# A change to a kernel

A Trainium2 kernel in raw Bass. Each change is traced through the code before it is run; then its result is given, and at the end why.

## The inputs

From the reference program:

~~~python
kernel_name = 'mk_macaron_d1_jaxref_r8_57b42b'
~~~

The reference program's inputs, by name, type and shape:

~~~text
L0_attn_x: float32 [32, 256, 128]
L0_attn_W_qk: float32 [128, 256]
L0_attn_b_qk: float32 [256]
L0_attn_W_v: float32 [128, 256]
L0_attn_b_v: float32 [256]
L0_attn_W_g: float32 [128, 256]
L0_attn_b_g: float32 [256]
L0_attn_W_o: float32 [256, 128]
L0_attn_b_o: float32 [128]
L0_ffn_Wfc_s: float32 [128, 512]
L0_ffn_bfc_s: float32 [512]
L0_ffn_Wproj_s: float32 [512, 128]
L0_ffn_bproj_s: float32 [128]
L0_ffn_Wr: float32 [128, 8]
L0_ffn_Wfc: float32 [8, 128, 512]
L0_ffn_bfc: float32 [8, 512]
L0_ffn_Wproj: float32 [8, 512, 128]
L0_ffn_bproj: float32 [8, 128]
~~~

## The kernel

This version passes the check below. Parts that the changes do not touch are left out, as marked.

~~~python
import math
from contextlib import ExitStack
import numpy as np
import concourse.bass as bass
from concourse import mybir
F32 = mybir.dt.float32
F32R = mybir.dt.float32r
U32 = mybir.dt.uint32
I32 = mybir.dt.int32
ALU = mybir.AluOpType
ACT = mybir.ActivationFunctionType
AX = mybir.AxisListType
ds = bass.ds
P = 128
SEQ = 256
TB = SEQ // P
HEADS, KD, VD = 16, 8, 16
VB = HEADS * VD
HID = 512
NE = 8
EX = NE + 1
JOB = 512
SUB = JOB // P
CH = HID // P
TOKENS = 32 * SEQ
SEQS = TOKENS // SEQ
BLOCKS = TOKENS // P
HALF = BLOCKS // 2
TILES = TOKENS // JOB
GRAIN = JOB // 2
MOST = TOKENS // 2 // GRAIN
PAIR_JOBS = NE // 2
HALF_JOBS = -(-(TOKENS // GRAIN + NE - 1) // 2)
ENTRIES = HALF_JOBS + PAIR_JOBS
JOBS = 2 * HALF_JOBS
LN_EPS = 1e-5
RMS_EPS = float(np.finfo(np.float32).eps)
DENOM_LO, DENOM_HI = 1.0, 50000.0
UP_RING, G_RING = 3, 8
PAIRS = HEADS // 2
QUADS, A_RING = HEADS // 4, 2
ROUTE, PLACE = 12, 42
HALF_TILES = TILES // 2
UP_SETS, STAGES = 3, 3
TURN_AT, SPLIT_AT, COUNT_AT, PLACE_AT = 1, 4, 15, 17
ROUTING_STEPS = {12: 4, 13: 5, 14: 5, 16: 1, 18: 12, 19: 12, 20: 12}
SHARED_FIRST = (16, 13)
CAUSAL = 3 * P
ROW = 2 * HID
C_ID, C_BEFORE, C_IOTA = 0, P, 2 * P
C_LOWER = C_IOTA + NE
C_FULL = C_LOWER + NE * NE
C_EVEN = C_FULL + MOST
C_ENTRY = C_EVEN + PAIR_JOBS
C_END = C_ENTRY + 2 * ENTRIES
def job_order():
    shared = [("shared", t) for t in range(TILES)]
    pairs, whole = ([[("routed", HALF_JOBS * half + k) for k in ks] for half in range(2)]
                    for ks in (range(PAIR_JOBS), range(PAIR_JOBS, HALF_JOBS)))
    routed_order = []
    for half in range(2):
        for i, pair in enumerate(pairs[half]):
            routed_order += [pair] + whole[half][3 * i:3 * i + 3]
        routed_order += whole[half][3 * PAIR_JOBS:]
    assert sorted(routed_order) == sorted(pairs[0] + whole[0] + pairs[1] + whole[1])
    jobs, routed_before, shared_before, sets_before = [], 0, 0, 0
    for layer in range(2):
        order = shared[:SHARED_FIRST[layer]] + routed_order + shared[SHARED_FIRST[layer]:]
        for at, (kind, k) in enumerate(order):
            routed = kind == "routed"
            pair = routed and k % HALF_JOBS < PAIR_JOBS
            sets = range(sets_before, sets_before + (2 if pair else 1 if routed else 0))
            entry = ENTRIES * (k // HALF_JOBS) + (2 * (k % HALF_JOBS) if pair else k % HALF_JOBS + PAIR_JOBS)
            jobs.append({"n": len(jobs), "layer": layer, "routed": routed, "k": k, "half": k // HALF_JOBS if routed else None,
                         "first": at == 0, "last": at == len(order) - 1, "ordinal": routed_before if routed else shared_before,
                         "pair": pair, "sets": sets, "entry": entry})
            routed_before += routed
            shared_before += not routed
            sets_before += len(sets)
    return jobs
def set_users(jobs):
    return {s: (job, i) for job in jobs for i, s in enumerate(job["sets"])}
def down_schedule(jobs):
    users, slots, last = set_users(jobs), {}, -1
    for s, (job, i) in sorted(users.items()):
        free = users[s - 2][0]["n"] + 2 if s >= 2 else 0
        at = min(max(job["n"], free, last + (i > 0)), job["n"] + 1)
        assert at >= free
        slots.setdefault(at, []).append(s)
        last = at
    return slots
def ffn_programs(nc, m):
    sb, pb, sem = m["placed"]("ffn", m["region"]), m["bank"], m["sem"]
    jobs = job_order()
    of_layer = [[job for job in jobs if job["layer"] == layer] for layer in range(2)]
    routed_jobs = [job for job in jobs if job["routed"]]
    users, down_slots = set_users(jobs), down_schedule(jobs)
    x, w_hi, w_lo, ident = m["x"], m["w_hi"], m["w_lo"], m["ident"][:]
    slot, gate, ring, wr, biases = m["slot"], m["gate"], m["ring"], m["wr"], m["biases"]
    eps, half_neg, euler, egap = m["eps"], m["half_neg"], m["euler"], m["egap"]
    xn = sb("xn", [P, BLOCKS, P])
    again = m["placed"]("ffn_again", m["region"])
    w_up = [again("w_up2", [P, 2, HID], F32R)]
    w_down = [sb("w_down0", [P, 2, HID], F32R), again("w_down1", [P, 2, HID], F32R)]
    big_odd = again("big1", [P, 4 * JOB])
    w_up = [sb(f"w_up{i}", [P, 2, HID], F32R) for i in range(2)] + w_up
    big_even = m["placed"]("ffn_big", m["region"] + 4 * (BLOCKS * P + 6 * HID))("big0", [P, 4 * JOB])
    h = [sb(f"h{i}", [P, 2 * JOB]) for i in range(4)]
    const, ones = sb("const", [P, C_END]), sb("ones", [P, P])
    before = const[:, C_BEFORE:C_BEFORE + P]
    xf = [sb(f"xf{i}", [P, JOB]) for i in range(2)]
    xj = [sb(f"xj{i}", [P, SUB, P]) for i in range(2)]
    stats = [sb(f"stats{i}", [P, SUB, 6]) for i in range(2)]
    mv = [sb(f"mv{i}", [P, SUB, 2]) for i in range(2)]
    veps, rstd = sb("veps", [P, SUB]), [sb(f"rstd{i}", [P, SUB]) for i in range(2)]
    mv1, veps1, rstd1, shifted = sb("mv1", [P, HALF, 2]), *(sb(n, [P, HALF]) for n in ("veps1", "rstd1", "shifted"))
    logits = sb("logits", [P, HALF, NE])
    gap, egap1 = sb("gap", [P, BLOCKS]), sb("egap1", [P, BLOCKS])
    best = [sb(f"best{i}", [P, HALF]) for i in range(2)]
    number, total, counts = sb("number", [P, HALF]), sb("total", [P, NE]), sb("counts", [P, NE])
    parts_of, start, end = (sb(n, [P, 2, NE]) for n in ("parts_of", "start", "end"))
    first_slot, whole_slots, shift = (sb(n, [P, NE]) for n in ("first_slot", "whole_slots", "shift"))
    pairs, above = sb("pairs", [P, 2, NE, NE]), sb("above", [P, PAIR_JOBS])
    pad, over, slot_f = sb("pad", [P, 1]), sb("over", [P, ENTRIES]), sb("slot_f", [P, BLOCKS])
    expert, table = sb("expert", [P, ENTRIES]), sb("table", [P, 2 * ENTRIES], I32)
    x_hi, x_lo = sb("x_hi", [P, JOB], F32R), sb("x_lo", [P, JOB], F32R)
    h_hi = [sb(f"h_hi{i}", [P, 2 * JOB], F32R) for i in range(2)]
    h_lo = [sb(f"h_lo{i}", [P, 2 * JOB], F32R) for i in range(2)]
    bias_up = [sb(f"bias_up{i}", [P, CH]) for i in range(UP_SETS)]
    bias_down = [sb(f"bias_down{i}", [P, 1]) for i in range(2)]
    y_sb, y_rows = xf[0], sb("y_rows", [P, SUB, P])
    staging = m["placed"]("ffn_stage", m["region"] + 4 * BLOCKS * P)
    stage = [staging(f"stage{i}", [P, ROW])[:] for i in range(STAGES)]
    up_ps = [pb(i) for i in range(UP_RING)]
    y_ps, t_ps, b_ps = pb(3), pb(4), pb(5)
    turn_ps, r_ps = pb(6), pb(7)
    logits_ps, counts_ps, total_ps = r_ps[:, 0:HALF * NE], r_ps[0:BLOCKS, HALF * NE:HALF * NE + NE], r_ps[:, HALF * NE + NE:HALF * NE + 2 * NE]
    loaded_x = [sem(f"loaded_x{i}") for i in range(3)]
    loaded_small, loaded_const = sem("loaded_small"), sem("loaded_const")
    loaded_w = [sem(f"loaded_w{i}") for i in range(STAGES)]
    w_hi_done, w_lo_done = sem("w_hi_done"), sem("w_lo_done")
    cleared, stored, preset = [sem(f"cleared{i}") for i in range(2)], sem("stored"), sem("preset")
    var_eps1, rstd1_done, shift_done = sem("var_eps1"), sem("rstd1_done"), sem("shift_done")
    stats_step, var_eps, rstd_done, xn_done = sem("stats_step"), sem("var_eps"), sem("rstd_done"), sem("xn_done")
    xn_turned, xf_done, logits_done = sem("xn_turned"), sem("xf_done"), sem("logits_done")
    route, gap_done, egap_done, gate_step = sem("route"), sem("gap_done"), sem("egap_done"), sem("gate_step")
    counted, placed, totalled = sem("counted"), sem("placed"), sem("totalled")
    table_done, slots_done = sem("table_done"), sem("slots_done")
    x_loaded = [sem(f"x_loaded{i}") for i in range(2)]
    x_turned, x_hi_done, x_lo_done = sem("x_turned"), sem("x_hi_done"), sem("x_lo_done")
    up_ready, down_ready = [sem(f"up_ready{i}") for i in range(UP_SETS)], sem("down_ready")
    up_done, gelu_done, hi_done, lo_done = sem("up_done"), sem("gelu_done"), sem("hi_done"), sem("lo_done")
    down_half, y_taken, y_turned = sem("down_half"), sem("y_taken"), sem("y_turned")
    rows_done, y_stored, x_updated = sem("rows_done"), m["y_stored"], sem("x_updated")
    scattered, gathered, combined = [sem(f"scattered{i}") for i in range(2)], m["gathered"], sem("combined")
    STATS = 2 * SUB
    counted_here = {"updates": 0, "combined": 0}
    def rows_of(dram, job):
        at = SUB * (job["k"] % HALF_JOBS)
        return dram[job["half"]][:, at:at + SUB, :]
    def up_weights_at(s):
        return 48 * (s // UP_SETS + 1)
    def norms_over(layer):
        return {"scattered": 16 * BLOCKS * (layer + 1), "turned": JOBS * layer + TILES * layer + HALF_TILES}
    def gathers(layer, half):
        first = BLOCKS * (2 * layer + half)
        return range(first, first + BLOCKS)
    def block_and_choice(k):
        return k // BLOCKS % 2 * HALF + k % BLOCKS // 2, k % 2
    def sync_const(sp):
        sp.dma_start(const[:], m["const_dram"]).then_inc(loaded_const, 16)
    def sync_load(sp):
        sp.dma_start(x[:, 0:2 * SUB, :], m["x_dram"][:, 0:2 * SUB, :]).then_inc(loaded_x[0], 16)
        sp.dma_start(ident, m["ident_dram"]).then_inc(loaded_small, 16)
        sync_const(sp)
        for dst, src in ((wr[:], m["wr_dram"]), (biases[:], m["bias_dram"])):
            sp.dma_start(dst, src).then_inc(loaded_small, 16)
        sp.dma_start(x[:, 2 * SUB:HALF, :], m["x_dram"][:, 2 * SUB:HALF, :]).then_inc(loaded_x[1], 16)
        sync_weights(sp, 0)
        sp.dma_start(x[:, HALF:, :], m["x_dram"][:, HALF:, :]).then_inc(loaded_x[2], 16)
        sync_clear(sp, 0)
        for e in range(1, STAGES):
            sync_weights(sp, e)
        sync_clear(sp, 1)
        for e in range(STAGES, EX):
            sync_weights(sp, e)
        sp.wait_ge(w_lo_done, EX)
    def sync_weights(sp, e):
        if e >= STAGES:
            sp.wait_ge(w_lo_done, e - STAGES + 1)
        up, down = m["w_dram"][e]
        sp.dma_start(stage[e % STAGES][:, 0:HID], up).then_inc(loaded_w[e % STAGES], 16)
        sp.dma_start(stage[e % STAGES][:, HID:].rearrange("p (c n) -> p c n", c=CH), down).then_inc(loaded_w[e % STAGES], 16)
    def sync_clear(sp, half):
        if half == 0:
            sp.wait_ge(preset, 2)
        for t in range(HALF_JOBS):
            sp.dma_start(m["x_slots"][half][:, SUB * t:SUB * (t + 1), :], y_rows[:]).then_inc(cleared[half], 16)
    def load_job(sp, job):
        ordinal = job["ordinal"]
        if ordinal >= 2:
            sp.wait_ge(x_turned, routed_jobs[ordinal - 2]["n"] + 1)
        sp.wait_ge(scattered[job["half"]], 16 * BLOCKS * (job["layer"] + 1))
        sp.dma_start(xj[ordinal % 2][:], rows_of(m["x_slots"], job)).then_inc(x_loaded[ordinal % 2], 16)
    def place_up(sp, job):
        sp.wait_ge(table_done, 2 * job["layer"] + job["half"] + 1)
        for at, s in enumerate(job["sets"]):
            e = sp.value_load(table[0:1, job["entry"] + at:job["entry"] + at + 1], min_val=1, max_val=NE)
            if s >= UP_SETS:
                sp.wait_ge(gelu_done, CH * (users[s - UP_SETS][0]["n"] + 1))
            if s % UP_SETS == 2:
                sp.wait_ge(scattered[0], norms_over(job["layer"])["scattered"])
                sp.wait_ge(x_turned, norms_over(job["layer"])["turned"])
            for i, part in enumerate((w_hi, w_lo)):
                sp.dma_start(w_up[s % UP_SETS][:, i, :].bitcast(F32), part[:, ds(e, 1), 0:HID].squeeze(1).bitcast(F32))\
                  .then_inc(up_ready[s % UP_SETS], 16)
            sp.dma_start(bias_up[s % UP_SETS][:], biases[:, ds(e, 1), 0:CH].squeeze(1)).then_inc(up_ready[s % UP_SETS], 16)
    def sync_jobs(sp, layer):
        for job in of_layer[layer]:
            if job["routed"]:
                load_job(sp, job)
                place_up(sp, job)
    def sync_store(sp, half):
        for t in range(half * TILES // 2, (half + 1) * TILES // 2):
            sp.wait_ge(combined, gathers(1, half)[0] + 2 * SUB * (t - half * TILES // 2 + 1))
            sp.wait_ge(x_updated, TILES + t + 1)
            sp.dma_start(m["out_dram"][:, SUB * t:SUB * (t + 1), :], x[:, SUB * t:SUB * (t + 1), :]).then_inc(stored, 16)
    def sync_end(sp):
        sp.wait_ge(stored, 16 * TILES)
        for half in range(2):
            sp.wait_ge(cleared[half], 16 * HALF_JOBS)
        sp.wait_ge(y_stored, 16 * 2 * JOBS)
    def turn_rows(pe, layer, t):
        at = TILES * layer + t
        pe.wait_ge(xn_done, SUB * (at + 1))
        in_head = t < HALF_TILES
        back = 2 if in_head else 1
        if at >= back:
            pe.wait_ge(xf_done, at - back + 1)
        if t == HALF_TILES:
            pe.wait_ge(slots_done, 2 * layer + 1)
        bank = t_ps if in_head and t % 2 == 0 else turn_ps
        for j in range(SUB):
            last = pe.transpose(bank[:, j * P:(j + 1) * P], xn[:, SUB * t + j, :], ident)
        last.then_inc(xn_turned, 1)
    def score_rows(pe, layer, t):
        pe.wait_ge(xf_done, TILES * layer + t + 1)
        if t == HALF_TILES:
            pe.wait_ge(route, PLACE * 2 * layer + ROUTE + 3)
        for j in range(SUB):
            cols = slice((SUB * (t % HALF_TILES) + j) * NE, (SUB * (t % HALF_TILES) + j + 1) * NE)
            last = pe.matmul(logits_ps[:, cols], xf[t % 2 if t < HALF_TILES else 1][:, j * P:(j + 1) * P], wr[:], start=True, stop=True)
        last.then_inc(logits_done, 1)
    def count_rows(pe, q):
        chosen = chosen_of(q)
        pe.wait_ge(loaded_const, 16 * (q // 2 + 1))
        pe.wait_ge(route, PLACE * q + ROUTE)
        for e in range(NE):
            last = pe.matmul(counts_ps[:, e:e + 1], chosen[:, e, :], ones[:, 0:1], start=True, stop=True)
        last.then_inc(counted, 1)
    def place_rows(pe, q):
        chosen, ahead = chosen_of(q), ahead_of(q)
        pe.wait_ge(route, PLACE * q + ROUTE + 2)
        pe.matmul(total_ps, ones[0:BLOCKS, :], counts[0:BLOCKS, :], start=True, stop=True).then_inc(totalled, 1)
        pe.matmul(turn_ps, before, chosen.rearrange("p e c -> p (e c)"), start=True, stop=False)
        pe.matmul(turn_ps, ones[0:BLOCKS, :], ahead.rearrange("p e c -> p (e c)"), start=False, stop=True).then_inc(placed, 1)
    def tensor_route(pe, layer):
        if layer == 0:
            pe.wait_ge(loaded_small, 48)
        for t in range(HALF_TILES):
            turn_rows(pe, layer, t)
            if t:
                score_rows(pe, layer, t - 1)
        score_rows(pe, layer, HALF_TILES - 1)
        count_rows(pe, 2 * layer)
        place_rows(pe, 2 * layer)
    def tensor_between(pe, layer, i):
        t = HALF_TILES + i - TURN_AT
        if HALF_TILES <= t - 1 < TILES:
            score_rows(pe, layer, t - 1)
        if HALF_TILES <= t < TILES:
            turn_rows(pe, layer, t)
        if i == COUNT_AT:
            count_rows(pe, 2 * layer + 1)
        if i == PLACE_AT:
            place_rows(pe, 2 * layer + 1)
    def shares(job):
        return [slice(i * GRAIN, (i + 1) * GRAIN) for i in range(2)] if job["pair"] else [slice(0, JOB)]
    def tensor_jobs(pe, layer):
        def turn(job):
            if job["routed"]:
                pe.wait_ge(x_loaded[job["ordinal"] % 2], 16 * (job["ordinal"] // 2 + 1))
            else:
                pe.wait_ge(xn_done, SUB * (TILES * layer + job["k"] + 1))
            for j in range(SUB):
                rows = xj[job["ordinal"] % 2][:, j, :] if job["routed"] else xn[:, SUB * job["k"] + j, :]
                last = pe.transpose(t_ps[:, j * P:(j + 1) * P], rows, ident)
            last.then_inc(x_turned, 1)
        def up(job):
            n = job["n"]
            pe.wait_ge(x_lo_done, n + 1)
            for s in job["sets"]:
                pe.wait_ge(up_ready[s % UP_SETS], up_weights_at(s))
            weights = [(w_up[s % UP_SETS][:, 0, :], w_up[s % UP_SETS][:, 1, :]) for s in job["sets"]]\
                or [(w_hi[:, 0, 0:HID], w_lo[:, 0, 0:HID])]
            for c in range(CH):
                q = CH * n + c
                if q >= UP_RING:
                    pe.wait_ge(gelu_done, q if c == 0 else q - UP_RING + 1)
                for cols, parts in zip(shares(job), weights):
                    bank = up_ps[c % UP_RING][:, cols]
                    hi, lo = (part[:, c * P:(c + 1) * P] for part in parts)
                    pe.matmul(bank, hi, x_hi[:, cols], start=True, stop=False)
                    pe.matmul(bank, hi, x_lo[:, cols], start=False, stop=False)
                    last = pe.matmul(bank, lo, x_hi[:, cols], start=False, stop=True)
                last.then_inc(up_done, 1)
# ... lines 317 to 335 left out
        def back(job):
            pe.wait_ge(y_taken, job["n"] + 1)
            if not job["first"]:
                earlier = jobs[job["n"] - 1]
                pe.wait_ge(rows_done if earlier["routed"] else x_updated, earlier["ordinal"] + 1)
            for j in range(SUB):
                last = pe.transpose(b_ps[:, j * P:(j + 1) * P], y_sb[:, j * P:(j + 1) * P], ident)
            last.then_inc(y_turned, 1)
# ... lines 344 to 359 left out
    def take_turned(act, layer, t):
        at = TILES * layer + t
        act.wait_ge(xn_turned, at + 1)
        in_head = t < HALF_TILES
        back = 2 if in_head else 1
        if at >= back:
            act.wait_ge(logits_done, at - back + 1)
        act.activation(xf[t % 2 if in_head else 1][:], t_ps if in_head and t % 2 == 0 else turn_ps, ACT.Copy).then_inc(xf_done, 1)
    def round_weights(act, e):
        act.wait_ge(loaded_w[e % STAGES], 32 * (e // STAGES + 1))
        act.activation(w_hi[:, e, :], stage[e % STAGES], ACT.Copy).then_inc(w_hi_done, 1)
    def scalar_route(act, layer):
        if layer == 0:
            act.wait_ge(loaded_small, 48)
        for t in range(HALF_TILES):
            take_turned(act, layer, t)
            if layer == 0 and t == 3:
                round_weights(act, 0)
    def scalar_between(act, layer, i):
        t = HALF_TILES + i
        if t < TILES:
            act.wait_ge(shift_done, layer + 1)
            for j in range(SUB):
                n = SUB * t + j
                act.activation(xn[:, n, :], x[:, n, :], ACT.Identity, bias=shifted[:, n - HALF:n - HALF + 1],
                               scale=rstd1[:, n - HALF:n - HALF + 1]).then_inc(xn_done, 1)
        t = HALF_TILES + i - TURN_AT - 1
        if HALF_TILES <= t < TILES:
            take_turned(act, layer, t)
        if layer == 0 and 1 <= i - SPLIT_AT < EX:
            round_weights(act, i - SPLIT_AT)
    def scalar_jobs(act, layer):
        def take_x(job):
            n = job["n"]
            act.wait_ge(x_turned, n + 1)
            if n:
                act.wait_ge(up_done, CH * n)
            act.activation(x_hi[:], t_ps, ACT.Copy).then_inc(x_hi_done, 1)
        def place_down(s):
# ... lines 399 to 402 left out
            if s % 2:
                act.wait_ge(scattered[0], norms_over(layer)["scattered"])
                act.wait_ge(x_turned, norms_over(layer)["turned"])
            e = act.value_load(table[0:1, job["entry"] + at:job["entry"] + at + 1], min_val=1, max_val=NE)
            if s >= 2:
# ... lines 408 to 437 left out
        def take_rows(job):
            act.wait_ge(y_turned, job["n"] + 1)
            if job["ordinal"]:
                act.wait_ge(y_stored, 16 * job["ordinal"])
            else:
                for half in range(2):
                    act.wait_ge(cleared[half], 16 * HALF_JOBS)
            act.activation(y_rows[:].rearrange("p j c -> p (j c)"), b_ps, ACT.Copy).then_inc(rows_done, 1)
            act.wait_ge(rows_done, job["ordinal"] + 1)
            act.dma_start(rows_of(m["y_slots"], job), y_rows[:]).then_inc(y_stored, 16)
# ... lines 448 to 467 left out
    def vector_preset(dve):
        dve.memset(half_neg[:], -0.5)
        dve.memset(eps[:], LN_EPS)
        dve.memset(euler[:], float(np.e))
        dve.memset(y_rows[:], 0.0).then_inc(preset, 2)
        dve.wait_ge(loaded_small, 48)
    def chosen_of(q):
        return (big_odd if q % 2 else big_even)[:, 0:JOB].rearrange("p (e c) -> p e c", e=NE)
    def ahead_of(q):
        return (big_odd if q % 2 else big_even)[0:BLOCKS, JOB:2 * JOB].rearrange("p (e c) -> p e c", e=NE)
    def row_stats(dve, layer, t):
        at, scaled = TILES * layer + t, HALF_TILES * layer + t
        if layer == 0:
            dve.wait_ge(loaded_x[0 if t < 2 else 1 if t < HALF_TILES else 2], 16)
# ... lines 482 to 489 left out
    def split_weights(dve, e):
        dve.wait_ge(w_hi_done, e + 1)
        dve.tensor_tensor(w_lo[:, e, :], stage[e % STAGES], w_hi[:, e, :].bitcast(F32), ALU.subtract).then_inc(w_lo_done, 1)
    def vector_between(dve, layer, i, routing):
        if layer == 0 and 2 <= i - SPLIT_AT < EX + 1:
            split_weights(dve, i - SPLIT_AT - 1)
        for _ in range(ROUTING_STEPS.get(i, 0)):
            next(routing, None)
    def choose_and_place(dve, q):
# ... lines 499 to 509 left out
        if half:
            dve.wait_ge(scattered[0], norms_over(layer)["scattered"])
            dve.wait_ge(x_turned, norms_over(layer)["turned"])
            dve.wait_ge(slots_done, q)
        else:
            dve.memset(ones[:], 1.0)
            dve.wait_ge(loaded_const, 16 * (layer + 1))
        dve.wait_ge(logits_done, TILES * layer + HALF_TILES * (half + 1))
        dve.tensor_copy(logits[:].rearrange("p n e -> p (n e)"), logits_ps).then_inc(route, 1)
        yield
# ... lines 520 to 638 left out
    def vector_route(dve, layer):
# ... lines 640 to 649 left out
        for step, _ in enumerate(choose_and_place(dve, 2 * layer)):
            if step == ROUTE:
                for t in range(middle, TILES):
                    row_stats(dve, layer, t)
        dve.wait_ge(rstd1_done, layer + 1)
        dve.scalar_tensor_tensor(shifted[:], mv1[:, :, 0], -1.0, rstd1[:], ALU.mult, ALU.mult).then_inc(shift_done, 1)
    def normalise(dve, layer, t):
        dve.wait_ge(rstd_done, HALF_TILES * layer + t + 1)
        for j in range(SUB):
            dve.tensor_scalar(xn[:, SUB * t + j, :], x[:, SUB * t + j, :], mv[t % 2][:, j, 0:1], rstd[t % 2][:, j:j + 1],
                              ALU.subtract, ALU.mult).then_inc(xn_done, 1)
    def vector_gates(dve, q):
        rows = slice(q % 2 * HALF, (q % 2 + 1) * HALF)
        dve.wait_ge(egap_done, q + 1)
        dve.tensor_scalar(egap1[:, rows], egap[:, rows], 2.0, 2.0, ALU.mult, ALU.add).then_inc(gate_step, 1)
        dve.wait_ge(gate_step, 3 * q + 1)
        dve.reciprocal(gate[:, 0, rows], egap1[:, rows]).then_inc(gate_step, 1)
        dve.wait_ge(gate_step, 3 * q + 2)
        dve.tensor_tensor(gate[:, 1, rows], gate[:, 0, rows], egap[:, rows], ALU.mult).then_inc(gate_step, 1)
        dve.wait_ge(gate_step, 3 * q + 3)
    def combine(dve, k):
        n, choice = block_and_choice(k)
        dve.wait_ge(gathered[k % G_RING], 16 * (k // G_RING + 1))
        dve.wait_ge(x_updated, counted_here["updates"])
        if choice:
            dve.wait_ge(combined, k)
        dve.scalar_tensor_tensor(x[:, n, :], ring[:, k % G_RING, :], gate[:, choice, n:n + 1], x[:, n, :],
                                 ALU.mult, ALU.add).then_inc(combined, 1)
        counted_here["combined"] = k + 1
    def vector_jobs(dve, layer, meanwhile):
        def split_x(job):
            n = job["n"]
            dve.wait_ge(x_hi_done, n + 1)
            dve.tensor_tensor(x_lo[:], t_ps, x_hi[:].bitcast(F32), ALU.subtract).then_inc(x_lo_done, 1)
        def split_h(job, s):
            n = job["n"]
            buf = h[2 * (n % 2) + s]
            dve.wait_ge(gelu_done, CH * n + 2 * s + 2)
            if n:
                dve.wait_ge(down_half, 2 * n - 1 + s)
            dve.tensor_copy(h_hi[s][:], buf[:]).then_inc(hi_done, 1)
            dve.wait_ge(hi_done, 2 * n + s + 1)
            dve.tensor_tensor(h_lo[s][:], buf[:], h_hi[s][:].bitcast(F32), ALU.subtract).then_inc(lo_done, 1)
        def update(job):
            t = job["k"]
            dve.wait_ge(y_turned, job["n"] + 1)
            if counted_here["combined"]:
                dve.wait_ge(combined, counted_here["combined"])
            rows = x[:, SUB * t:SUB * (t + 1), :].rearrange("p j c -> p (j c)")
            dve.scalar_tensor_tensor(rows, b_ps, 0.5, rows, ALU.mult, ALU.add).then_inc(x_updated, 1)
            counted_here["updates"] += 1
        mine, routing = of_layer[layer], choose_and_place(dve, 2 * layer + 1)
        split_x(mine[0])
        for i, job in enumerate(mine):
            if i + 1 < len(mine):
                split_x(mine[i + 1])
            if i >= 2 and not mine[i - 2]["routed"]:
                update(mine[i - 2])
            split_h(job, 0)
            split_h(job, 1)
            vector_between(dve, layer, i, routing)
            meanwhile(i)
        for job in mine[-2:]:
            if not job["routed"]:
                update(job)
    def row_scale(pool, layer, t):
        at, scaled = TILES * layer + t, HALF_TILES * layer + t
        pool.wait_ge(stats_step, STATS * (at + 1))
        if scaled:
            pool.wait_ge(rstd_done, scaled)
        pool.tensor_tensor(veps[:], mv[t % 2][:, :, 1], eps[:], ALU.add).then_inc(var_eps, 1)
        pool.wait_ge(var_eps, scaled + 1)
        if at >= 2:
            pool.wait_ge(xn_done, SUB * (at - 1))
        pool.tensor_tensor(rstd[t % 2][:], veps[:], half_neg[:], ALU.pow).then_inc(rstd_done, 1)
    def pool_route(pool, layer):
        if layer == 0:
            pool.wait_ge(preset, 1)
        for t in range(HALF_TILES):
            row_scale(pool, layer, t)
        pool.wait_ge(stats_step, STATS * TILES * (layer + 1))
        if layer:
            pool.wait_ge(xn_done, SUB * TILES * layer)
        pool.tensor_tensor(veps1[:], mv1[:, :, 1], eps[:, 0:1].to_broadcast([P, HALF]), ALU.add).then_inc(var_eps1, 1)
        pool.wait_ge(var_eps1, layer + 1)
        pool.tensor_tensor(rstd1[:], veps1[:], half_neg[:, 0:1].to_broadcast([P, HALF]), ALU.pow).then_inc(rstd1_done, 1)
    def slots_of(half, k):
        col = half * BLOCKS + (k % 2) * HALF + k // 2
        return bass.IndirectOffsetOnAxis(ap=slot[:, col:col + 1], axis=0)
    def pool_scatter(pool, q):
        layer, half = q // 2, q % 2
        pool.wait_ge(slots_done, q + 1)
        pool.wait_ge(xn_done, SUB * (TILES * layer + HALF_TILES * (half + 1)))
        if layer == 0:
            pool.wait_ge(cleared[half], 16 * HALF_JOBS)
        for k in range(BLOCKS):
            pool.indirect_dma_start(m["x_slot_rows"][half], slots_of(half, k), xn[:, half * HALF + k // 2, :], None)\
                .then_inc(scattered[half], 16)
        rows = slice(half * HALF, (half + 1) * HALF)
        pool.wait_ge(gap_done, q + 1)
        pool.tensor_tensor(egap[:, rows], euler[:, rows], gap[:, rows], ALU.pow).then_inc(egap_done, 1)
    def pool_gather(pool, k):
        layer, half = k // (2 * BLOCKS), k // BLOCKS % 2
        pool.wait_ge(y_stored, 16 * (JOBS * layer + HALF_JOBS * (half + 1)))
        if k >= G_RING:
            pool.wait_ge(combined, k - G_RING + 1)
        pool.indirect_dma_start(ring[:, k % G_RING, :], None, m["y_slot_rows"][half], slots_of(half, k % BLOCKS))\
            .then_inc(gathered[k % G_RING], 16)
    return {"sync_const": sync_const, "sync_load": sync_load, "sync_jobs": sync_jobs, "sync_store": sync_store, "sync_end": sync_end,
            "tensor_route": tensor_route, "tensor_jobs": tensor_jobs, "scalar_route": scalar_route, "scalar_jobs": scalar_jobs,
            "vector_preset": vector_preset, "vector_route": vector_route, "vector_gates": vector_gates, "combine": combine,
            "vector_jobs": vector_jobs, "pool_route": pool_route, "pool_scatter": pool_scatter, "pool_gather": pool_gather,
            "gathers": gathers}
def retention_programs(nc, m):
    sb, pb = m["placed"]("ret", m["region"]), m["bank"]
    def sem(n):
        return m["sem"]("ret_" + n)
    seqs = SEQS
    x, ident = m["x"], m["ident"][:]
    parts = sb("parts", [P, 2, 2, SEQ], F32R)
    x_hi = [sb(f"x_hi{i}", [P, SEQ], F32R) for i in range(2)]
    x_lo = [sb(f"x_lo{i}", [P, SEQ], F32R) for i in range(2)]
    v = [sb(f"v{i}", [P, TB, PAIRS, 3, VD]) for i in range(2)]
    r_turned = sb("r_turned", [P, TB * VB])
    mask = sb("mask", [P, 2 * P])
    decay = sb("decay", [P, 2, SEQ])
    wqk_hi = sb("wqk_hi", [P, 2 * P], F32R)
    wqk_lo = sb("wqk_lo", [P, 2 * P], F32R)
    wvg_hi = sb("wvg_hi", [P, 2 * VB], F32R)
    wvg_lo = sb("wvg_lo", [P, 2 * VB], F32R)
    wo = sb("wo", [P, VB // P, P])
    bvg = sb("bvg", [P, 2 * VB])
    bo = sb("bo", [P, P])
    f = sb("f", [P, 2, SEQ])
    sums = sb("sums", [P, SEQ])
    bqk = sb("bqk", [P, 2])
    pick = sb("pick", [P, 32 + QUADS - 1])
    eps = sb("eps", [P, TB])
    half_neg = sb("half_neg", [P, TB])
    power = sb("power", [P, TB * HEADS])
    w_qk, w_vg = sums, f[:].rearrange("p k t -> p (k t)")
    xn = sb("xn", [P, TB, P])
    carrier = sb("carrier", [P, 1])
    stats = sb("stats", [P, TB, 6])
    mv = sb("mv", [P, TB, 2])
    veps = sb("veps", [P, TB])
    rstd = sb("rstd", [P, TB])
    qk = [sb(f"qk{i}", [P, QUADS, 2, SEQ], F32R) for i in range(2)]
    gates = [sb(f"gates{i}", [P, TB, VB]) for i in range(2)]
    masked = [sb(f"masked{i}", [P, 4, CAUSAL]) for i in range(QUADS)]
    absed = [sb(f"absed{i}", [P, 4, CAUSAL]) for i in range(A_RING)]
    r_sb = [sb(f"r_sb{i}", [P, TB * VB]) for i in range(2)]
    square = sb("square", [P, TB * VB])
    denom = sb("denom", [P, TB * HEADS])
    ssum = sb("ssum", [P, TB * HEADS])
    gated_t = square
    s_ps = pb(0, 4).rearrange("p (r i c) -> p r i c", r=2, i=2)
    r_ps, a_ps, t_ps = pb(4), pb(5), pb(6)
    p_ps = pb(7).rearrange("p (k t) -> p k t", k=2)
    loaded = sem("loaded")
    split_hi, split_lo, preset = sem("split_hi"), sem("split_lo"), sem("preset")
    stats_step, var_eps, rstd_done, xn_done = sem("stats_step"), sem("var_eps"), sem("rstd_done"), sem("xn_done")
    bias_added = sem("bias_added")
    xn_turned, x_hi_done, x_lo_done = sem("xn_turned"), sem("x_hi_done"), sem("x_lo_done")
    qk_projected, v_projected, g_projected = sem("qk_projected"), sem("v_projected"), sem("g_projected")
    f_done, hi_done, lo_done = sem("f_done"), sem("hi_done"), sem("lo_done")
    qk_spread, qk_loaded = sem("qk_spread"), sem("qk_loaded")
    v_done, g_done = sem("v_done"), sem("g_done")
    scored, mask_done, off_done, mixed = sem("scored"), sem("mask_done"), sem("off_done"), sem("mixed")
    abs_done, summed = sem("abs_done"), sem("summed")
    sums_taken, sums_turned = sem("sums_taken"), sem("sums_turned")
    r_evicted, r_back, r_taken, square_done = sem("r_evicted"), sem("r_back"), sem("r_taken"), sem("square_done")
    norm_step, root_done, r_gated, norm_applied = sem("norm_step"), sem("root_done"), sem("r_gated"), sem("norm_applied")
    gated_turned, gated_t_done, out_done, x_updated = sem("gated_turned"), sem("gated_t_done"), sem("out_done"), sem("x_updated")
    jobs_over = 16 * JOBS
    STATS, NORM = 2 * TB, 4
    def first(b):
        return b == 0
    def after(b, n):
        return b > n
    def before_end(b, n):
        return b < seqs - n
    def sync_load(sp):
        for dst, src in ((w_qk[:], m["w_qk_dram"]), (w_vg, m["w_vg_dram"]), (bqk[:], m["b_qk_dram"]),
                         (decay[:].rearrange("p k t -> p (k t)"), m["decay_dram"]),
                         (bvg[:], m["b_vg_dram"].partition_broadcast(P)), (mask[:], m["mask_dram"]),
                         (wo[:], m["w_o_dram"]), (bo[:], m["b_o_dram"].partition_broadcast(P))):
            sp.dma_start(dst, src).then_inc(loaded, 16)
    def sync(sp):
        def spread(b, par):
            sp.wait_ge(lo_done, b + 1)
            if not first(b):
                sp.wait_ge(qk_loaded, 16 * b)
            for copy in range(4):
                src = parts[:].bitcast(F32).rearrange("p k h t -> p (k h) t")
                of_q, of_k = copy // 2, 2 + copy % 2
                sp.dma_start(m["qk_copies"][:, copy], src[:, of_q:of_k + 1:of_k - of_q, :]).then_inc(qk_spread, 16)
            sp.wait_ge(qk_spread, 64 * (b + 1))
            if after(b, 1):
                sp.wait_ge(scored, PAIRS * (b - 1))
            sp.dma_start(qk[par][:].bitcast(F32).rearrange("p g k t -> p g (k t)"), m["qk_rows"]).then_inc(qk_loaded, 16)
        for b in range(seqs):
            spread(b, b % 2)
    def tensor(pe):
        def turn(b):
            pe.wait_ge(xn_done, TB * (b + 1))
            if isinstance(b, int) and b == 1:
                pe.wait_ge(g_done, 1)
            elif not first(b):
                pe.wait_ge(g_done, b - 1)
            for j in range(TB):
                last = pe.transpose(p_ps[:, 0, j * P:(j + 1) * P], xn[:, j, :], ident)
            last.then_inc(xn_turned, 1)
        def project_qk(b, par):
            pe.wait_ge(x_lo_done, b + 1)
            for k in range(2):
                cols = slice(k * P, (k + 1) * P)
                pe.matmul(p_ps[:, k, :], wqk_hi[:, cols], x_hi[par][:], start=True, stop=False)
                pe.matmul(p_ps[:, k, :], wqk_hi[:, cols], x_lo[par][:], start=False, stop=False)
                last = pe.matmul(p_ps[:, k, :], wqk_lo[:, cols], x_hi[par][:], start=False, stop=True)
            last.then_inc(qk_projected, 1)
        def project_rows(par, cols, done):
            for j in range(TB):
                hi, lo = (part[par][:, j * P:(j + 1) * P] for part in (x_hi, x_lo))
                pe.matmul(p_ps[:, j, :], hi, wvg_hi[:, cols], start=True, stop=False)
                pe.matmul(p_ps[:, j, :], hi, wvg_lo[:, cols], start=False, stop=False)
                last = pe.matmul(p_ps[:, j, :], lo, wvg_hi[:, cols], start=False, stop=True)
            last.then_inc(done, 1)
        def project_v(b, par):
            if first(b):
                pe.wait_ge(f_done, 1)
            elif before_end(b, 1):
                pe.wait_ge(f_done, b + 2)
            else:
                pe.wait_ge(g_done, b)
            project_rows(par, slice(0, VB), v_projected)
        def project_g(b, par):
            pe.wait_ge(v_done, b + 1)
            project_rows(par, slice(VB, 2 * VB), g_projected)
        def scores(b, par, p):
            if p == 0:
                pe.wait_ge(qk_loaded, 16 * (b + 1))
            if not first(b) or p >= 2:
                pe.wait_ge(off_done, PAIRS * b + p - 1)
            for block_of_k in (1, 0):
                for i in range(2):
                    g, j = (2 * p + i) // 4, (2 * p + i) % 4
                    rows = slice(32 * j, 32 * j + 32)
                    q, k = qk[par][rows, g, 0, block_of_k * P:SEQ], qk[par][rows, g, 1, block_of_k * P:(block_of_k + 1) * P]
                    out = s_ps[:, p % 2, i, P:SEQ] if block_of_k else s_ps[:, p % 2, i, SEQ:2 * SEQ]
                    last = pe.matmul(out, k, q, start=True, stop=True)
            last.then_inc(scored, 1)
        def mix(b, par, half, i):
            if i == 0:
                pe.wait_ge(off_done, PAIRS * b + 4 * half + 4)
                if half == 0:
                    pe.wait_ge(v_done, b + 1)
                    if not first(b):
                        pe.wait_ge(r_evicted, b)
            base = half * SEQ
            for j in range(TB):
                for quarter in range(4):
                    p = 4 * half + quarter
                    rows = slice(32 * quarter, 32 * quarter + 32)
                    values = v[par][:, j, p, i:i + 2, :].rearrange("p a d -> p (a d)")
                    scores_of = masked[p // 2][:, 2 * (p % 2) + i, :]
                    src = scores_of[:, 0:P] if j else scores_of[:, P:3 * P]
                    last = pe.matmul(r_ps[rows, base + j * P:base + SEQ], values, src,
                                     start=(i == 0 and j == 0), stop=(i == 1 and j == 1))
            if i == 1:
                last.then_inc(mixed, 1)
        def add_up(b, r):
            pe.wait_ge(abs_done, QUADS * b + r + 1)
            if r == 0 and not first(b):
                pe.wait_ge(sums_taken, b)
            one = pick[:, QUADS - 1 - r:QUADS - 1 - r + 32]
            for j in range(TB):
                for quarter in range(4):
                    rows = slice(32 * quarter, 32 * quarter + 32)
                    cols = slice(0, P) if j else slice(P, CAUSAL)
                    last = pe.matmul(a_ps[rows, j * P:SEQ], one, absed[r % A_RING][:, quarter, cols],
                                     start=(r == 0 and j == 0), stop=(r == QUADS - 1 and j == 1))
            last.then_inc(summed, 1)
        def turn_r(b):
            pe.wait_ge(r_evicted, b + 1)
            if after(b, 1):
                pe.wait_ge(x_updated, b - 1)
            for j in range(TB):
                for k in range(VB // P):
                    last = pe.transpose(t_ps[:, j * VB + k * P:j * VB + (k + 1) * P],
                                        r_turned[:, k * SEQ + j * P:k * SEQ + (j + 1) * P], ident)
            last.then_inc(r_back, 1)
        def turn_sums(b):
            pe.wait_ge(sums_taken, b + 1)
            pe.wait_ge(square_done, b + 1)
            for j in range(TB):
                last = pe.transpose(t_ps[:, j * P:(j + 1) * P], sums[:, j * P:(j + 1) * P], ident)
            last.then_inc(sums_turned, 1)
        def turn_gated(b, par):
            pe.wait_ge(norm_applied, b + 1)
            if before_end(b, 1):
                pe.wait_ge(norm_step, NORM * (b + 1) + 1)
            else:
                pe.wait_ge(x_updated, b)
            for j in range(TB):
                for k in range(VB // P):
                    last = pe.transpose(t_ps[:, k * SEQ + j * P:k * SEQ + (j + 1) * P],
                                        r_sb[par][:, j * VB + k * P:j * VB + (k + 1) * P], ident)
            last.then_inc(gated_turned, 1)
        def project_out(b):
            pe.wait_ge(gated_t_done, b + 1)
            for j in range(TB):
                for k in range(VB // P):
                    last = pe.matmul(t_ps[:, j * P:(j + 1) * P], gated_t[:, k * SEQ + j * P:k * SEQ + (j + 1) * P],
                                     wo[:, k, :], start=(k == 0), stop=(k == VB // P - 1))
            last.then_inc(out_done, 1)
        def sequence(b, par):
            for p in range(PAIRS):
                if p < PAIRS - 1:
                    scores(b, par, p + 1)
                elif before_end(b, 1):
                    scores(b + 1, 1 - par, 0)
                if p == 0:
                    if not first(b):
                        add_up(b - 1, 2)
                    if after(b, 2):
                        turn_gated(b - 3, 1 - par)
                if p == 1:
                    if before_end(b, 2):
                        turn(b + 2)
                    if not first(b):
                        mix(b - 1, 1 - par, 1, 0)
                if p == 2 and not first(b):
                    mix(b - 1, 1 - par, 1, 1)
                    add_up(b - 1, 3)
                if p == 3:
                    if after(b, 2):
                        project_out(b - 3)
                    if before_end(b, 2):
                        project_qk(b + 2, par)
                if p == 4:
                    add_up(b, 0)
                    if not first(b):
                        turn_r(b - 1)
                if p == 5:
                    if before_end(b, 1):
                        project_v(b + 1, 1 - par)
                    add_up(b, 1)
                if p == 6:
# ... lines 999 to 1029 left out
    def scalar_prepare(act):
        act.wait_ge(loaded, 128)
        act.activation(wqk_hi[:], w_qk[:], ACT.Copy).then_inc(split_hi, 1)
        act.activation(wvg_hi[:], w_vg, ACT.Copy).then_inc(split_hi, 1)
    def scalar(act):
        def take_x(b, par):
            act.wait_ge(xn_turned, b + 1)
            act.activation(x_hi[par][:], p_ps[:, 0, :], ACT.Copy).then_inc(x_hi_done, 1)
        def round_qk(b):
            act.wait_ge(f_done, b + 1)
            if not first(b):
                act.wait_ge(qk_spread, 64 * b)
            act.activation(parts[:, :, 0, :], f[:], ACT.Copy).then_inc(hi_done, 1)
        def take_off(b, p):
            act.wait_ge(mask_done, PAIRS * b + p + 1)
            heads = slice(2 * (p % 2), 2 * (p % 2) + 2)
            act.activation(masked[p // 2][:, heads, 2 * P:3 * P], s_ps[:, p % 2, :, 3 * P:4 * P], ACT.Copy).then_inc(off_done, 1)
        def magnitudes(b, q):
            act.wait_ge(off_done, PAIRS * b + 2 * q + 2)
            if not first(b) or q >= A_RING:
                act.wait_ge(summed, QUADS * b + q - A_RING + 1)
            act.activation(absed[q % A_RING][:], masked[q][:], ACT.Abs).then_inc(abs_done, 1)
        def evict_r(b):
            act.wait_ge(mixed, 2 * (b + 1))
            if not first(b):
                act.wait_ge(r_back, b)
            act.activation(r_turned[:], r_ps, ACT.Copy).then_inc(r_evicted, 1)
        def take_r(b, par):
            act.wait_ge(r_back, b + 1)
            if after(b, 1):
                act.wait_ge(gated_turned, b - 1)
            act.activation(r_sb[par][:], t_ps, ACT.Copy).then_inc(r_taken, 1)
            if after(b, 1):
                act.wait_ge(out_done, b - 1)
            act.activation(square[:], t_ps, ACT.Square).then_inc(square_done, 1)
        def take_sums(b):
            act.wait_ge(summed, QUADS * (b + 1))
            if not first(b):
                act.wait_ge(sums_turned, b)
            act.activation(sums[:], a_ps[:, 0:SEQ], ACT.Copy).then_inc(sums_taken, 1)
        def take_gated(b):
            act.wait_ge(gated_turned, b + 1)
            if before_end(b, 1):
                act.wait_ge(norm_step, NORM * (b + 1) + 3)
            act.activation(gated_t[:], t_ps, ACT.Copy).then_inc(gated_t_done, 1)
# ... lines 1075 to 1135 left out
        def prep_normalise(b):
            dve.wait_ge(rstd_done, b + 1)
            dve.wait_ge(stats_step, STATS * (b + 1))
            if not first(b):
                dve.wait_ge(xn_turned, b)
            for j in range(TB):
                dve.tensor_scalar(xn[:, j, :], x[:, ds(TB * b + j, 1), :].squeeze(1), mv[:, j, 0:1],
                                  rstd[:, j:j + 1], ALU.subtract, ALU.mult).then_inc(xn_done, 1)
        def split_x(b, par):
            dve.wait_ge(x_hi_done, b + 1)
            dve.tensor_tensor(x_lo[par][:], p_ps[:, 0, :], x_hi[par][:].bitcast(F32), ALU.subtract).then_inc(x_lo_done, 1)
        def fold_decay(b):
            dve.wait_ge(qk_projected, b + 1)
            if not first(b):
                dve.wait_ge(lo_done, b)
            for k in range(2):
                last = dve.scalar_tensor_tensor(f[:, k, :], p_ps[:, k, :], bqk[:, k:k + 1], decay[:, k, :], ALU.add, ALU.mult)
            last.then_inc(f_done, 1)
        def split_qk(b):
            dve.wait_ge(hi_done, b + 1)
            dve.tensor_tensor(parts[:, :, 1, :], f[:], parts[:, :, 0, :].bitcast(F32), ALU.subtract).then_inc(lo_done, 1)
        def take_v(b, par):
            dve.wait_ge(v_projected, b + 1)
            if after(b, 1):
                dve.wait_ge(mixed, 2 * (b - 1))
            pairs = "p (q i d) -> p q i d"
            for j in range(TB):
                last = dve.tensor_tensor(v[par][:, j, :, 0:3:2, :], p_ps[:, j, :].rearrange(pairs, q=PAIRS, i=2),
                                         bvg[:, 0:VB].rearrange(pairs, q=PAIRS, i=2), ALU.add)
            last.then_inc(v_done, 1)
        def take_g(b, par):
            dve.wait_ge(g_projected, b + 1)
            if after(b, 1):
                dve.wait_ge(r_gated, b - 1)
            dve.tensor_tensor(gates[par][:], p_ps, bvg[:, VB:2 * VB].unsqueeze(1).to_broadcast([P, TB, VB]), ALU.add)\
               .then_inc(g_done, 1)
        def apply_mask(b, p):
            dve.wait_ge(scored, PAIRS * b + p + 1)
            if not first(b):
                dve.wait_ge(mixed, 2 * (b - 1) + p // 4 + 1)
                dve.wait_ge(abs_done, QUADS * (b - 1) + p // 2 + 1)
            heads = slice(2 * (p % 2), 2 * (p % 2) + 2)
            dve.tensor_tensor(masked[p // 2][:, heads, 0:2 * P], s_ps[:, p % 2, :, P:3 * P],
                              mask[:].unsqueeze(1).to_broadcast([P, 2, 2 * P]), ALU.mult).then_inc(mask_done, 1)
# ... lines 1180 to 1189 left out
        def norm_power(b):
            base = NORM * b
            dve.wait_ge(norm_step, base + 2)
            dve.wait_ge(square_done, b + 1)
            if not first(b):
                dve.wait_ge(norm_applied, b)
            dve.tensor_reduce(ssum[:], square[:].rearrange("p (h d) -> p h d", d=VD), AX.X, ALU.add).then_inc(norm_step, 1)
            dve.wait_ge(norm_step, base + 3)
            dve.scalar_tensor_tensor(ssum[:], ssum[:], 1.0 / VD, denom[:], ALU.mult, ALU.add).then_inc(norm_step, 1)
        def norm_apply(b, par):
            wide = r_sb[par][:].rearrange("p (h d) -> p h d", d=VD)
            dve.wait_ge(r_gated, b + 1)
            dve.wait_ge(root_done, b + 1)
            dve.tensor_tensor(wide, wide, ssum[:].unsqueeze(2).to_broadcast([P, TB * HEADS, VD]), ALU.mult)\
               .then_inc(norm_applied, 1)
        def update(b):
            dve.wait_ge(out_done, b + 1)
            dve.wait_ge(bias_added, b + 1)
            rows = x[:, ds(TB * b, TB), :].rearrange("p j c -> p (j c)")
            dve.tensor_tensor(rows, t_ps[:, 0:SEQ], rows, ALU.add).then_inc(x_updated, 1)
# ... lines 1210 to 1261 left out
        def prep_rstd(b):
            pool.wait_ge(stats_step, STATS * (b + 1))
            if not first(b):
                pool.wait_ge(xn_done, TB * b)
            pool.tensor_tensor(veps[:], mv[:, :, 1], eps[:], ALU.add).then_inc(var_eps, 1)
            pool.wait_ge(var_eps, b + 1)
            pool.tensor_tensor(rstd[:], veps[:], half_neg[:], ALU.pow).then_inc(rstd_done, 1)
        def add_bias(b):
            pool.wait_ge(xn_done, TB * (b + 1))
            rows = x[:, ds(TB * b, TB), :]
            pool.tensor_tensor(rows, rows, bo[:].unsqueeze(1).to_broadcast([P, TB, P]), ALU.add).then_inc(bias_added, 1)
        def apply_gates(b, par):
            pool.wait_ge(r_taken, b + 1)
            pool.wait_ge(g_done, b + 1)
            flat = r_sb[par][:].rearrange("p (j c) -> p j c", j=TB)
            pool.tensor_tensor(flat, flat, gates[par][:], ALU.mult).then_inc(r_gated, 1)
        def root(b):
            pool.wait_ge(norm_step, NORM * (b + 1))
            pool.tensor_tensor(ssum[:], ssum[:], power[:], ALU.pow).then_inc(root_done, 1)
# ... lines 1281 to 1307 left out
def build(nc, x, const, mask, decay, w_qk, b_qk, w_vg, b_vg, w_o, b_o, wfc_s, wproj_s, wr, wfc, wproj, biases,
          x_slots, y_slots, qk_copies, out):
    ctx = ExitStack()
    with ctx:
        def sb(n, shape, dt=F32):
            return ctx.enter_context(nc.sbuf_tensor(n, shape, dt))
        def sem(n):
            return ctx.enter_context(nc.semaphore(n))
        psum = ctx.enter_context(nc.psum_tensor("psum", [P, 8, 512], F32))
        def bank(k, count=1):
            return psum[:, k:k + count, :].rearrange("p k c -> p (k c)")
        def placed(prefix, start):
            at = [start]
            def allocate(n, shape, dt=F32):
                t = nc.alloc_sbuf_tensor_at(f"{prefix}_{n}", shape, dt, offset=at[0])
                at[0] += -(-4 * math.prod(shape[1:]) // 32) * 32
                assert at[0] <= nc.sbuf_top, (prefix, n, at[0], nc.sbuf_top)
                return t
            return allocate
# ... lines 1327 to 1349 left out
        def spread(ks, i, start, each):
            return ks[max(0, (i - start) * each):max(0, (i - start + 1) * each)]
# ... lines 1352 to 1364 left out
        def _(pe):
            ffn["tensor_route"](pe, 0)
            ffn["tensor_jobs"](pe, 0)
            ret["tensor"](pe)
            ffn["tensor_route"](pe, 1)
            ffn["tensor_jobs"](pe, 1)
        @block.scalar
        def _(act):
            ffn["scalar_route"](act, 0)
            ffn["scalar_jobs"](act, 0)
            ret["scalar_prepare"](act)
            ret["scalar"](act)
            ffn["scalar_route"](act, 1)
            ffn["scalar_jobs"](act, 1)
        @block.vector
        def _(dve):
            def in_jobs(layer):
                first_gather = TILES + HALF_JOBS + 4
                last_gather = TILES + JOBS + 3
                def meanwhile(i):
                    i += TILES - SHARED_FIRST[layer]
                    if i == first_gather:
                        ffn["vector_gates"](dve, 2 * layer)
# ... lines 1388 to 1395 left out
            def in_retention(b, p):
                for k in spread(gathers(0, 1), 2 * b + p - 1, 0, 2) if p in (1, 2) else ():
                    ffn["combine"](dve, k)
# ... lines 1399 to 1410 left out
            def in_retention(b, place):
                for k in gathers(0, 1)[4 * (b + 1) + place:4 * (b + 1) + (4 if place == 2 else place + 1)]:
                    ffn["pool_gather"](pool, k)
# ... lines 1414 to 1427 left out
def causal_mask():
    tri = np.triu(np.ones((P, P)))
    return np.concatenate([tri, tri], axis=1).astype(np.float32)
def decay_factors():
    gamma = (1.0 - 2.0 ** (-5.0 - np.arange(HEADS)))[:, None]
    at = np.arange(SEQ)[None, :]
    scale = np.sqrt((1.0 - gamma ** (at + 1)) / (1.0 - gamma))
    both = np.stack([gamma ** (at - P) / scale, gamma ** (P - at)], axis=1)
    return np.repeat(both, KD, axis=0).reshape(P, 2 * SEQ).astype(np.float32)
# ... lines 1437 to 1450 left out
def kernel(L0_attn_x, L0_attn_W_qk, L0_attn_b_qk, L0_attn_W_v, L0_attn_b_v, L0_attn_W_g, L0_attn_b_g,
# ... lines 1452 to 1478 left out
    for name, a in arrays.items():
        a = np.ascontiguousarray(a)
        feeds[f"in_{name}"] = a
        args.append(nc.dram_tensor(f"in_{name}", a.shape, mybir.dt.from_np(a.dtype), kind="ExternalInput").ap())
    for name in ("x_slots", "y_slots"):
        args.append([nc.dram_tensor(f"{name}{half}", (HALF_JOBS * JOB, P), F32).ap() for half in range(2)])
    args.append(nc.dram_tensor("qk_copies", (4 * P, 2 * SEQ), F32).ap())
    args.append(nc.dram_tensor("out", feeds["in_x"].shape, F32, kind="ExternalOutput").ap())
# ... lines 1487 to 1490 left out
~~~

## The check

Each version is built for the chip and then run in the instruction-level simulator with its race detector on. The run must end, and the outputs must be finite and agree with the reference within bounds. A version can fail by a data race, a semaphore race, a deadlock, NaN or inf, wrong values, a read of memory that it has not written, or a refusal by the build. The simulator fills memory that was never written with NaN and refuses most reads of bytes that still belong to an earlier tile.

## Change 1, to the kernel above

~~~diff
--- before.py
+++ after.py
@@ -44,7 +44,7 @@
 UP_SETS, STAGES = 3, 3
 TURN_AT, SPLIT_AT, COUNT_AT, PLACE_AT = 1, 4, 15, 17
 ROUTING_STEPS = {12: 4, 13: 5, 14: 5, 16: 1, 18: 12, 19: 12, 20: 12}
-SHARED_FIRST = (16, 13)
+SHARED_FIRST = (13, 13)
 CAUSAL = 3 * P
 ROW = 2 * HID
 C_ID, C_BEFORE, C_IOTA = 0, P, 2 * P
~~~

### Trace

1. The diff has one hunk. `SHARED_FIRST = (16, 13)` becomes `(13, 13)`. `job_order` uses it for layer 0's order, and `in_jobs` uses it in `i += TILES - SHARED_FIRST[layer]`. No buffer, bank, shape or semaphore is declared differently. What moves is the job number `n` of layer 0's routed jobs and of shared tiles 13 to 15.

2. Constants: TILES = 8192/512 = 16, HALF_TILES = 8, HALF_JOBS = ceil(39/2) = 20, JOBS = 40, EX = 9, STAGES = 3. A layer has 56 jobs. Before, layer 0 had shared 0..15 at n = 0..15 and its first routed job (a pair, sets 0 and 1) at n = 16. Now shared 0..12 take n = 0..12, the first routed pair is n = 13, the 40 routed jobs run to n = 52, and shared 13..15 take 53..55.

3. Does the build assert in `down_schedule`? Set 0: at = 13. Set 1: max(13, 0, 14) = 14, within n+1. Set 2 belongs to job 14: free = 13+2 = 15, at = min(15, 15) = 15. This is the earlier sequence shifted by three. Between the layers there are 3+13 = 16 shared jobs, which only gives more room. `sorted(routed_order)` is unaffected. No assert fires here.

4. `meanwhile(i)` now adds 3 in layer 0, so `first_gather` = 16+20+4 = 40 is met at i = 37. Part of `in_jobs` is left out, so the rest is not judged. It comes far later than the places below.

5. Which work is tied to the job index in layer 0? `vector_between` runs `split_weights(dve, i - SPLIT_AT - 1)` for 2 <= i-4 < 10, so i = 6 gives e = 1, i = 11 gives e = 6, i = 12 gives e = 7 and i = 13 gives e = 8. Each adds 1 to `w_lo_done`. The call for e = 0 is in lines left out (`vector_route` is only partly printed). `split_weights` is the printed code's only incrementer of `w_lo_done`, and nine experts bring it to 9. The last is added at i = 13.

6. Who needs `w_lo_done` = 9? `sync_load` ends with `sp.wait_ge(w_lo_done, EX)`, that is 9. `sync_jobs`, with `load_job` and `place_up`, runs on the same SP queue. The SP block itself is left out of `build`, but `sync_load` brings in x and the weights that all routing depends on, so it precedes the routed loads. No routed load of layer 0 is therefore issued before `w_lo_done` reaches 9.

7. Does DVE reach i = 13 without a routed job? In `vector_jobs`, iteration i first runs `split_x(mine[i + 1])`, then `split_h(job, 0)`, `split_h(job, 1)`, then `vector_between`. First trip: i = 0 splits shared jobs 0 and 1. Middle trip: i = 11 runs `split_x(mine[12])`, shared tile 12, then `split_weights(6)`, leaving `w_lo_done` at 7 (e = 0..6). Trip i = 12 starts with `split_x(mine[13])`, where mine[13] is now the routed pair, n = 13, ordinal 0.

8. That call executes `dve.wait_ge(x_hi_done, 14)`. ACT increments it in `take_x` of job 13, after `act.wait_ge(x_turned, 14)`. PE's `turn` of job 13 takes the routed branch: `pe.wait_ge(x_loaded[0], 16)`. Only SP's `load_job` increments `x_loaded[0]`, behind `sp.wait_ge(w_lo_done, 9)`.

9. Can `w_lo_done` get from 7 to 9 otherwise? It needs e = 7 at the end of trip 12 and e = 8 at the end of trip 13, both behind the blocked wait on DVE's own instruction stream. ACT's `round_weights` only raises `w_hi_done`. The ring is therefore DVE on `x_hi_done`, ACT on `x_turned`, PE on `x_loaded[0]`, SP on `w_lo_done`, and back to DVE.

10. Was the ring absent before? With 16 first, `split_x(mine[16])` came at i = 15, after trip 13 had raised `w_lo_done` to 9, so SP was already free. With 13 in layer 1, `sync_load` is long past and nothing is split. That explains why the second entry alone may be 13.

11. Might another fault be met earlier? `place_down` for set 0 now falls in slot 13, and `stage0` occupies the same 4096 bytes as `w_down0` (both start at region + 32768). Whether ACT waits there is in lines left out, so it is not judged. Trips 0..11 touch only shared jobs with printed waits unchanged.

12. Weighing: the closed ring of steps 7 to 9 holds on every schedule, since each link is a program-order wait on one engine. The staging overlap is only a possibility. The forecast is that the run stops with DVE at job index 12 of layer 0, waiting for ever.

Verdict before the run: it deadlocks (chance of passing: 2 in 100).

### Result

The version deadlocked.

~~~text
DeadlockException: Deadlock detected!
simulate(): machine quiescent with 15 timeline(s) still parked — deadlock:
  Core 0: ACT waits for PE, PE waits for SP, SP waits for DVE, DVE waits for ACT.
  Core 0: ACT is stuck at I-14755 (EventSemaphore, just before kernel.py:397): x_turned (Sem144) is 13 and must be >= 14. PE I-4257 (Matmult, kernel.py:297) would add 1, but comes 3 instructions after I-4254, where PE is stuck; 98 more instructions would add to it.
  Core 0: PE is stuck at I-4254 (Matmult, kernel.py:297): x_loaded0 (Sem142) is 0 and must be >= 16. SP I-236 (DMACopy, kernel.py:204) would add 16, but comes 1 instruction after I-235, where SP is stuck; 39 more instructions would add to it.
  Core 0: SP is stuck at I-235 (EventSemaphore, just before kernel.py:204): w_lo_done (Sem118) is 7 and must be >= 9. DVE I-22198 (TensorTensor, kernel.py:492) would add 1, but comes 8 inst
~~~

## Trying a fix

Steps 5 to 9 found this: DVE stopped with w_lo_done at 7, SP needs 9 before x_loaded0. SPLIT_AT must bring both missing splits into trip 11. Layer 0 now also ends with shared jobs, which y_stored's jobs_over misses; SP and Pool likely need x_updated before retention reuses the region.

~~~diff
--- before.py
+++ after.py
@@ -43,5 +43,5 @@
 HALF_TILES = TILES // 2
 UP_SETS, STAGES = 3, 3
-TURN_AT, SPLIT_AT, COUNT_AT, PLACE_AT = 1, 4, 15, 17
+TURN_AT, SPLIT_AT, COUNT_AT, PLACE_AT = 1, 2, 15, 17
 ROUTING_STEPS = {12: 4, 13: 5, 14: 5, 16: 1, 18: 12, 19: 12, 20: 12}
 SHARED_FIRST = (13, 13)
@@ -221,4 +221,5 @@
                 load_job(sp, job)
                 place_up(sp, job)
+        sp.wait_ge(x_updated, TILES * (layer + 1))
     def sync_store(sp, half):
         for t in range(half * TILES // 2, (half + 1) * TILES // 2):
@@ -752,4 +753,6 @@
         layer, half = k // (2 * BLOCKS), k // BLOCKS % 2
         pool.wait_ge(y_stored, 16 * (JOBS * layer + HALF_JOBS * (half + 1)))
+        if k == BLOCKS:
+            pool.wait_ge(x_updated, TILES)
         if k >= G_RING:
             pool.wait_ge(combined, k - G_RING + 1)
~~~

With SPLIT_AT at 2, expert 8 is rounded in ACT's trip 10 and split in DVE's trip 11, which the failing run completed, so w_lo_done reaches 9 before split_x of job 13. The two x_updated waits keep retention off xn until shared tiles 13 to 15 end. Left-out gather scheduling after trip 55, retention's presets, and place_down's ordering remain risks, though layer 1 already runs the same job order. Chance of passing: 72 in 100.

The patched version passed the check.

The run confirms that the ring is gone; it was not run on a chip. `SPLIT_AT` 2 cures it, but not by bringing "both missing splits into trip 11": expert 7 goes in trip 10, expert 8 in 11. What waits on `jobs_over` stands in left-out lines, so the need for the two `x_updated` waits is not shown, and neither was tested alone. They may guard a real reuse: if both programs get the same `region`, the printed allocations put retention's `bvg`, which SP loads, on the bytes of `xn` blocks 52 to 55, which are shared tile 13. They also order more than that: Pool's gathers of half 1 now wait for the late shared jobs, and SP waits at the end of layer 1 too, where no retention follows.

## Why change 1 failed

The deciding rule is that an engine stops at its own unmet wait, and everything behind it in that stream stays unissued; it comes from the code and the message. Before the change, the first lookahead that needs a routed load came at the start of DVE's trip 15, after the last split at the end of trip 13; the change moved it to the start of trip 12, ahead of the last two splits. A chip would hang too: the Trainium skill's page on debugging hangs lists unsatisfiable semaphore waits as a cause.

The trace in hindsight. Steps 7 to 9 decided it. Step 5's split of expert 0 and step 6's order of `sync_load` before the routed loads rested on left-out lines; the printed 7 and SP's stop just before the load settle both. Step 11's overlap of `stage0` with `w_down0` was left open; the patched version keeps that layout and passes, but it also moves the splits two trips earlier and the wait in `place_down` is not printed, so the overlap in the failing version stays open. The trace did not look at retention's loads beside the three late shared jobs. The patch adds order there, but no run shows a race without it.

To carry over. When jobs that need a load are moved earlier in a software-pipelined loop, find the trip whose lookahead first waits on that load, and check that every increment the loading queue waits for before it issues that load can happen without passing that wait: on the waiting engine's own stream, it must be issued ahead of it.
